# A change to a kernel

A Trainium2 kernel in Tile. Each change is traced through the code before it is run; then its result is given, and at the end why.

## The inputs

From the reference program:

~~~python
kernel_name = 'mk_flamingo_gated_d2_seqx_r4_b9f3e1'
~~~

The reference program's inputs, by name, type and shape:

~~~text
x: float32 [32, 112, 256]
ctx_512: float32 [32, 375, 128]
g_xattn: float32 [2]
g_ffn: float32 [2]
L0_xattn_Wq: float32 [256, 256]
L0_xattn_bq: float32 [256]
L0_xattn_Wk: float32 [128, 256]
L0_xattn_bk: float32 [256]
L0_xattn_Wv: float32 [128, 256]
L0_xattn_bv: float32 [256]
L0_xattn_Wo: float32 [256, 256]
L0_xattn_bo: float32 [256]
L0_ffn_wf: float32 [256, 256]
L0_ffn_uf: float32 [256, 256]
L0_ffn_bf: float32 [256]
L0_ffn_wi: float32 [256, 256]
L0_ffn_ui: float32 [256, 256]
L0_ffn_bi: float32 [256]
L0_ffn_wc: float32 [256, 256]
L0_ffn_uc: float32 [256, 256]
L0_ffn_bc: float32 [256]
L0_ffn_wo: float32 [256, 256]
L0_ffn_uo: float32 [256, 256]
L0_ffn_bo: float32 [256]
L0_ffn_in_c: float32 [256]
L1_xattn_Wq: float32 [256, 1024]
L1_xattn_Wk: float32 [128, 1024]
L1_xattn_Wv: float32 [128, 1024]
L1_xattn_Wo: float32 [1024, 256]
L1_xattn_bo: float32 [256]
L1_ffn_centroids: float32 [64, 256]
L1_ffn_expert_biases: float32 [64]
L1_ffn_Ws_up: float32 [256, 128]
L1_ffn_Ws_down: float32 [128, 256]
L1_ffn_W_up: float32 [64, 256, 128]
L1_ffn_W_down: float32 [64, 128, 256]
~~~

## The kernel

This version passes the check below. Parts that the changes do not touch are left out, as marked.

~~~python
from collections import deque
from contextlib import ExitStack
import concourse.bass as bass
import concourse.tile as tile
from concourse import mybir
from concourse._compat import with_exitstack
from concourse.masks import make_identity
F32 = mybir.dt.float32
F32R = mybir.dt.float32r
BF = mybir.dt.bfloat16
I32 = mybir.dt.int32
AF = mybir.ActivationFunctionType
ALU = mybir.AluOpType
AX = mybir.AxisListType
ET = mybir.EngineType
PSUM = bass.MemoryType.PSUM
DRAM = bass.MemoryType.DRAM
B, S, D = 32, 112, 256
# ... lines 19 to 21 left out
G = 4
NG = B // G
GT = G * S
INNER = 1024
E, F, TOPK = 64, 128, 8
# ... lines 27 to 30 left out
NT = (B * S * TOPK - E) // 128 + E
# ... lines 32 to 34 left out
NROW = 836
@with_exitstack
def flamingo_kernel(ctx: ExitStack, tc: tile.TileContext, a: dict, out: bass.AP):
    nc = tc.nc
    const = ctx.enter_context(tc.tile_pool(name="const", bufs=1))
    small = ctx.enter_context(tc.tile_pool(name="small", bufs=4))
    dram = ctx.enter_context(tc.tile_pool(name="dram", bufs=1, space=DRAM))
    ident = const.tile([128, 128], F32, tag="ident", name="ident")
    make_identity(nc, ident)
    cols = const.tile([128, 14], F32, tag="cols", name="cols")
    nc.sync.dma_start(cols, a["cols"])
    rows = const.tile([S, NROW], F32, tag="rows", name="rows")
    nc.scalar.dma_start(rows, a["rows"].partition_broadcast(S))
    tg = const.tile([S, 4], F32, tag="tg", name="tg")
    nc.scalar.activation(tg, rows[:, R_G : R_G + 4], AF.Tanh)
    xd = dram.tile([B, S, D], F32, tag="xd", name="xd")
    x2d = dram.tile([B, S, D], F32, tag="x2d", name="x2d")
    def inverse_std(var, n, tag):
        v = small.tile([S, n], F32, tag="rs_v", name=f"rs_v_{tag}")
# ... lines 54 to 75 stand in the diff
        if scale is None:
            nc.scalar.copy(hi, src)
            nc.vector.tensor_tensor(lo, src, hi.bitcast(F32), ALU.subtract)
        else:
            nc.scalar.activation(hi, src, AF.Copy, scale=scale)
            nc.vector.scalar_tensor_tensor(lo, src, scale, hi.bitcast(F32), ALU.mult, ALU.subtract)
    class Fill:
        def __init__(self, *names):
            self.queues = {n: deque() for n in names}
            self.order = deque(names)
        def add(self, name, pieces):
            self.queues[name].append(pieces)
        def one(self, name):
            q = self.queues[name]
            while q:
                try:
                    next(q[0])
                    return True
                except StopIteration:
                    q.popleft()
            return False
        def step(self, n=1, name=None):
            for _ in range(n):
                if name:
                    self.one(name)
                    continue
                for _ in range(len(self.order)):
                    self.order.rotate(-1)
                    if self.one(self.order[-1]):
                        break
        def drain(self, name=None):
            names = [name] if name else self.order
            while any(self.queues[m] for m in names):
                for m in names:
                    self.one(m)
# ... lines 111 to 115 left out
    line = const.tile([128, 128], F32, tag="line", name="line")
# ... lines 117 to 119 left out
    before = const.tile([S, S], BF, tag="before", name="before")
# ... lines 121 to 130 left out
    ybuf = dram.tile([B * S * TOPK, D], F32, tag="ybuf", name="ybuf")
    xTd = dram.tile([NG, 128, 2, GT], F32, tag="xTd", name="xTd")
# ... lines 133 to 143 left out
    def route(g, x4, pool, psum):
        mv, rstd = yield from row_stats(x4, f"e{g}")
        row = pool.tile([S, G, XR], F32, tag="row", name=f"row_{g}", bufs=2)
        for j in range(G):
            nc.vector.tensor_scalar(
                row[:, j, :D], x4[:, j, :], mv[:, j, 0:1], rstd[:, j : j + 1],
                ALU.subtract, ALU.mult,
# ... lines 151 to 170 left out
        rest = pool.tile([S, G, E], F32, tag="rest", name=f"rest_{g}")
# ... lines 172 to 175 left out
        nc.vector.tensor_tensor(
            biased, aff, rows[:, R_EB : R_EB + E].unsqueeze(1).to_broadcast([S, G, E]), ALU.add
        )
        for j in range(G):
            top = small.tile([S, TOPK], F32, tag="top", name=f"top_{g}_{j}")
            nc.vector.max(top, biased[:, j, :])
            nc.vector.match_replace(rest[:, j, :], top, biased[:, j, :], REPLACED)
            yield
        nc.vector.tensor_tensor(mask, rest, biased, ALU.not_equal)
# ... lines 185 to 187 left out
        def line_tile(name, dtype=F32, shape=(1, E), bufs=1):
            return small.tile(list(shape), dtype, tag=name, name=f"{name}_{g}", bufs=bufs)
# ... lines 190 to 196 left out
        nc.vector.tensor_scalar(up, routing["count"], 127.0, None, ALU.add)
# ... lines 198 to 205 left out
        nc.vector.tensor_tensor(new, routing["col"], col, ALU.subtract)
# ... lines 207 to 211 left out
        nc.vector.scalar_tensor_tensor(past, ti, end, past, ALU.is_ge, ALU.add)
# ... lines 213 to 216 left out
        nc.vector.tensor_scalar(m3[:, 0], blocks, 128.0, None, ALU.mult)
        nc.vector.tensor_copy(m3[:, 1], off)
        nc.vector.tensor_tensor(m3[:, 2], pc[:1, 3, :], routing["blocks"], ALU.subtract)
        nc.vector.scalar_tensor_tensor(m3[:, 2], m3[:, 2], 128.0, off, ALU.mult, ALU.subtract)
        has = line_tile("has")
        nc.vector.tensor_tensor(has, routing["blocks"], blocks, ALU.is_gt)
        nc.vector.tensor_tensor(has, has, m3[:, 2], ALU.mult)
        routing["off"] = line_tile("off", bufs=2)
        nc.vector.tensor_tensor(routing["off"], has, off, ALU.add)
# ... lines 226 to 230 left out
        nc.tensor.matmul(pr, before, mask, start=False, stop=False, **kw)
# ... lines 232 to 242 left out
        slot = pool.tile([S, G, E], F32, tag="rest", name=f"slot_{g}")
        by = [p3[:, i, :].unsqueeze(1).to_broadcast([S, G, E]) for i in range(3)]
        nc.vector.tensor_tensor(slot, rank, by[0], ALU.is_ge)
        nc.vector.tensor_tensor(slot, slot, by[2], ALU.mult)
        nc.vector.tensor_tensor(rank, rank, by[1], ALU.add)
        yield
        nc.vector.tensor_tensor(slot, slot, rank, ALU.add)
        nc.vector.scalar_tensor_tensor(slot, slot, 1.0, mask, ALU.add, ALU.mult)
# ... lines 251 to 255 left out
        for j in range(G):
            for k in range(TOPK):
                junk = small.tile([S, E], F32, tag="junk", name=f"junk_{g}_{j}_{k}", bufs=2)
                nc.vector.scalar_tensor_tensor(
                    junk, slot[:, j, :], row[:, j, C_POS + k : C_POS + k + 1], aff[:, j, :],
                    ALU.is_equal, ALU.mult, accum_out=w[:, j, k : k + 1],
# ... lines 262 to 265 left out
        nc.vector.tensor_scalar(w, w, 1.0, None, ALU.add)
        nc.vector.reciprocal(w, w)
        tot = small.tile([S, G], F32, tag="wtot", name=f"wtot_{g}")
        nc.vector.tensor_reduce(tot, w, AX.X, ALU.add)
        yield
        nc.vector.tensor_scalar(tot, tot, 1e-8, None, ALU.add)
        nc.vector.reciprocal(tot, tot)
        nc.vector.tensor_tensor(
            row[:, :, C_W : C_W + TOPK], w, tot.unsqueeze(2).to_broadcast([S, G, TOPK]), ALU.mult
        )
        pos = pool.tile([S, G, TOPK], I32, tag="pos", name=f"pos_{g}", bufs=2)
        nc.vector.tensor_scalar(pos, row[:, :, C_POS : C_POS + TOPK], -1.0, None, ALU.add)
        tc.keep_in_program_order(
            nc.vector.tensor_scalar(row[:, :, C_TOK], tok0, float(g * GT * TOPK), None, ALU.add)
        )
        yield
        for j in range(G):
            for k in range(TOPK):
                scatter(
                    "x", xbuf, bass.IndirectOffsetOnAxis(ap=pos[:, j, k : k + 1], axis=0),
                    row[:, j, :], None,
                )
            yield
    qkd = [dram.tile([4, 128, 2, G, DC], F32, tag=f"qkd{i}", name=f"qkd{i}") for i in range(2)]
    wvod = [dram.tile([128, NH, D], F32, tag=f"wvod{i}", name=f"wvod{i}") for i in range(2)]
    xTd0 = dram.tile([B, 128, 2, S], F32, tag="xTd0", name="xTd0")
    kd = [dram.tile([6, 2, 128, LKP], BF, tag=f"kd{i}", name=f"kd{i}") for i in range(2)]
# ... lines 293 to 298 stand in the diff
            pool = ph.enter_context(tc.tile_pool(name="a0", bufs=2))
            ps_s = ph.enter_context(tc.tile_pool(name="ps_s0", bufs=2, space=PSUM))
# ... lines 301 to 306 stand in the diff
            def load_x(g):
                x4s[g] = pool.tile([S, G, D], F32, tag="x4", name=f"x4_{g}", bufs=3)
                nc.sync.dma_start(x4s[g], a["x"][g * G : (g + 1) * G].rearrange("b s d -> s b d"))
            cTs = {}
            def load_context(b):
                raw = pool.tile([DC, LKP], F32, tag="raw", name=f"raw0_{b}", bufs=2)
                nc.sync.dma_start(raw, a["ctxT"][:, b, :])
                cT = [pool.tile([DC, LKP], F32R, tag=f"cT{i}", name=f"c0T{i}_{b}") for i in range(2)]
                nc.gpsimd.tensor_copy(cT[0], raw)
                nc.gpsimd.tensor_tensor(cT[1], raw, cT[0].bitcast(F32), ALU.subtract)
                cTs[b] = cT
            load_context(0)
            load_x(0)
            def weights(name, n, width, split_up, queue=nc.sync, pool=wp):
                raw = pool.tile([128, n, width], F32, tag=name, name=f"{name}_raw")
                queue.dma_start(raw, a[name].rearrange("(c p) m -> p c m", p=128))
                if not split_up:
                    return raw
                parts = [wp.tile([128, n, width], F32R, tag=f"{name}{i}", name=f"{name}_{i}") for i in range(2)]
                split(parts[0], parts[1], raw)
                return parts
            wk = weights("wk0", 1, D, True)
            wq = weights("wq0", 2, D, False)
# ... lines 330 to 338 stand in the diff
            qcols = wp.tile([128, 2], F32, tag="qcols", name="qcols")
            nc.vector.tensor_scalar(qcols, cols[:, C_BQ : C_BQ + 2], 0.25, None, ALU.mult)
            identb = wp.tile([S, S], BF, tag="identb", name="identb")
            nc.vector.tensor_copy(identb, ident[:S, :S])
            gbo = wp.tile([S, D], F32, tag="gbo0", name="gbo0")
            pb = psum([S, D], "pb")
            for c in range(2):
                bv = pool.tile([128, S], F32, tag="bv", name=f"bv{c}")
                nc.vector.tensor_scalar(
                    bv, ones[:, :S], cols[:, C_BV + c : C_BV + c + 1], None, ALU.mult
                )
                nc.tensor.matmul(pb, bv, wo[:, c, :], start=(c == 0), stop=(c == 1))
            nc.vector.tensor_tensor(gbo, pb, rows[:, R_BO0 : R_BO0 + D], ALU.add)
            nc.vector.tensor_scalar(gbo, gbo, tg[:, 0:1], None, ALU.mult)
            pad = wp.tile([128, XR], F32, tag="pad", name="pad")
            nc.vector.memset(pad, 0.0)
            nc.vector.memset(pad[:, C_TOK : C_TOK + 1], NONE)
            def clear(b):
                i0, i1 = b * NT // B, (b + 1) * NT // B
                tc.keep_in_program_order(
                    nc.sync.dma_start(
                        xbuf[i0 * 128 : i1 * 128].rearrange("(n p) r -> p n r", p=128),
                        pad.unsqueeze(1).to_broadcast([128, i1 - i0, XR]),
# ... lines 362 to 367 stand in the diff
                t = wp.tile([RP + 3, 8, LKP], BF, tag=f"kstack{i}", name=f"kstack{i}")
                nc.gpsimd.memset(t[RP:], 1.0)
                kbufs.append(t)
            kstacks, qstacks, vs = {}, {}, {}
            def three(hi_mid_lo, src, bias, name):
                p = hi_mid_lo
                n = src.shape[-1]
                rest = pool.tile([128, n], F32, tag=f"rest{n}", name=f"rest_{name}", bufs=1)
                nc.scalar.activation(p[0], src, AF.Identity, bias=bias)
                nc.vector.scalar_tensor_tensor(rest, src, bias, p[0], ALU.add, ALU.subtract)
                nc.vector.tensor_copy(p[1], rest)
                nc.vector.tensor_tensor(p[2], rest, p[1], ALU.subtract)
            def stack_keys(b, half):
                t = kbufs[(2 * b + half) % NK]
                nc.sync.dma_start(
                    t[:RP].rearrange("p h n -> p (h n)"),
                    kd[b % 2][:, half].rearrange("s (d h) n -> s d (h n)", h=8),
# ... lines 385 to 395 left out
            def keys_values(b):
                cT = cTs.pop(b)
# ... lines 398 to 409 left out
                    yield
                for s0, n in ((0, 3), (3, 2), (5, 1)):
                    nc.sync.dma_start(
                        kd[b % 2][s0 : s0 + n].rearrange("s c p n -> p (s c) n"),
                        kp[:, :n].rearrange("p s c n -> p (s c) n"),
                    )
                v_ = pool.tile([128, NKC, D], F32, tag="v", name=f"v_{b}", bufs=3)
                for k0, k1 in ((0, 2), (2, 3)):
                    pv = psum([128, k1 - k0, D], f"pv_{b}_{k0}")
                    n = CH[k0]
                    for kc in range(k0, k1):
                        for i, (u, v) in enumerate(((0, 0), (0, 1), (1, 0))):
                            nc.tensor.matmul(
                                pv[:n, kc - k0], cT[u][:, kc * 128 : kc * 128 + n], wv[v][:, 0, :],
                                start=(i == 0), stop=(i == 2),
                            )
# ... lines 426 to 442 stand in the diff
                    for j in range(G):
                        nc.tensor.transpose(
                            pt[:, j * S : (j + 1) * S], xn[:, j, c * 128 : (c + 1) * 128],
                            ident[:S, :S],
                        )
                    nc.scalar.copy(xT[:, c, :], pt)
                    yield
                qp = pool.tile([128, 2, 3, GT], BF, tag="qp", name=f"qp_{g}", bufs=1)
                for c in range(2):
                    pq = psum([128, GT], f"pq0_{g}_{c}")
                    for kc in range(2):
                        nc.tensor.matmul(
                            pq, wq[:, kc, c * 128 : (c + 1) * 128], xT[:, kc, :],
# ... lines 456 to 469 stand in the diff
                    state[:, m, :], ones[:, :S], cols[:, C_INC + m : C_INC + m + 1], 2.0,
# ... lines 471 to 493 stand in the diff
                        nc.tensor.transpose(
                            pt[:, j, c, :], xn[:, j, c * 128 : (c + 1) * 128], ident[:S, :S]
                        )
                nc.vector.tensor_copy(xT, pt)
                for j in range(2):
                    nc.sync.dma_start(xTd0[t0 + j], xT[:, j])
                yield
                def advance(gates, c, new):
                    nc.vector.scalar_tensor_tensor(
                        gates[:, 0, :], gates[:, 1, :], 1.0, gates[:, 0, :], ALU.add, ALU.mult
                    )
                    nc.vector.scalar_tensor_tensor(
                        gates[:, 2, :], gates[:, 2, :], 1.0, c, ALU.add, ALU.mult
                    )
                    nc.vector.scalar_tensor_tensor(
                        new, gates[:, 2, :], 0.5, gates[:, 0, :], ALU.mult, ALU.add
                    )
                pending = None
                for j in range(2):
                    t = t0 + j
                    c = rec["c"]
                    new = rp.tile([128, 2, S], F32, tag="c", name=f"c_{t}", bufs=2)
                    for m in range(2):
                        pg = ps_g.tile([128, 3, S], F32, tag="g", name=f"pg_{t}_{m}")
                        for q in range(3):
                            cs = slice(q * D + m * 128, q * D + m * 128 + 128)
                            for k in range(2):
                                nc.tensor.matmul(
                                    pg[:, q, :], wg[:, k, cs], xT[:, j, k, :],
# ... lines 523 to 527 left out
                        for q in range(3):
                            cs = slice(q * D + m * 128, q * D + m * 128 + 128)
                            for k in range(2):
                                nc.tensor.matmul(
                                    pg[:, q, :], ug[:, k, cs], c[:, k, :],
                                    start=False, stop=(q == 2 and k == 1), skip_group_check=True,
                                )
                        if m:
                            rec["c"] = new
                        gates = rp.tile([128, 3, S], F32, tag="gates", name=f"gates_{t}_{m}", bufs=2)
# ... lines 538 to 586 left out
                            nc.sync.dma_start(
                                wvod[i][:, 4 * hg + odd : 4 * hg + 4 : 2], f[i].bitcast(F32)
                            )
            nmaxs, pus, pTs, accs = {}, {}, {}, {}
            def scores(b, h):
                half = h // 8
                if h % 8 == 0:
                    nmaxs[b, half] = small.tile([S, 8], F32, tag="nmax", name=f"nmax0_{b}_{half}")
                ps = ps_s.tile([S, LKP], F32, tag="s", name=f"ps0_{b}_{h}")
                nc.tensor.matmul(
                    ps, qstacks[b, half][:RP, h % 8], kstacks[b, half][:RP, h % 8],
                    start=True, stop=True,
                )
                nc.vector.tensor_reduce(
                    nmaxs[b, half][:, h % 8 : h % 8 + 1], ps[:, :LKV], AX.X, ALU.max, negate=True
                )
            def maxima(b, half):
# ... lines 604 to 614 stand in the diff
                nc.scalar.copy(mT, pm)
                for s in range(3):
                    nc.sync.dma_start(
                        qstacks[b, half][RP + s : RP + s + 1],
                        mT[8 * s : 8 * s + 8],
                    )
            def exponentials(b, hq, kc):
                half = hq // 2
                n = CH[kc]
                n1 = min(LKP - kc * 128, 128)
                pt = ps_t.tile([128, GT], F32, tag="t", name=f"pt0_{b}_{hq}_{kc}")
                for j in range(4):
                    h = hq % 2 * 4 + j
                    nc.tensor.matmul(
                        pt[:n1, j * S : (j + 1) * S],
                        kstacks[b, half][:, h, kc * 128 : kc * 128 + n1],
                        qstacks[b, half][:, h], start=True, stop=True,
# ... lines 632 to 635 left out
                if kc == 1:
                    accs[b, hq] = pool.tile([128, GT], F32, tag="acc", name=f"acc_{b}_{hq}", bufs=5)
                    nc.gpsimd.tensor_tensor(accs[b, hq], pTs[b, hq, 0], pT, ALU.add)
                elif kc == 2:
                    nc.gpsimd.tensor_tensor(accs[b, hq][:n], accs[b, hq][:n], pT[:n], ALU.add)
            def attend(b, half, kc):
# ... lines 642 to 652 left out
                for q in range(2):
                    pTs.pop((b, 2 * half + q, kc))
            def finish(b):
                u = pool.tile([128, 4, S], F32, tag="usb", name=f"usb_{b}", bufs=1)
                nc.scalar.copy(u, pus.pop(b).rearrange("p a r s -> p (a r) s"))
                pz = psum([128, GT], f"pz_{b}")
                for q in range(4):
                    nc.tensor.matmul(
                        pz[32 * q : 32 * q + 32], ones[:, :32], accs.pop((b, q)),
# ... lines 662 to 670 left out
                inv = small.tile([S, NH], F32, tag="inv", name=f"inv0_{b}")
# ... lines 672 to 682 left out
                for r in range(2):
                    nc.vector.tensor_tensor(
                        o[:, :, :, r], puT[:, :, r, :, r],
                        invs[:, :, :, r].unsqueeze(3).to_broadcast([S, 2, 4, 16]), ALU.mult,
                    )
                yield
                yield
                poT = psum([128, 2, S], f"poT_{b}")
                of = o.rearrange("s a i r d -> s a (i r d)")
                for c in range(2):
                    nc.tensor.transpose(poT[:, c], of[:, c], ident[:S, :S])
                oT = pool.tile([128, 2, S], F32, tag="oT", name=f"oT_{b}", bufs=1)
                nc.scalar.copy(oT, poT)
                yield
                po = psum([S, D], f"po0_{b}")
                for c in range(2):
                    nc.tensor.matmul(po, oT[:, c], wo[:, c, :], start=(c == 0), stop=(c == 1))
                xb = x4s[b // G][:, b % G, :]
# ... lines 701 to 711 stand in the diff
                stack_queries(0, half)
            load_context(2)
            run(keys_values(1))
            for half in range(2):
                stack_keys(1, half)
                stack_queries(1, half)
            load_x(1)
            for h in range(16):
# ... lines 720 to 725 stand in the diff
            for b in range(B):
                clear(b)
                if b + 3 < B:
                    load_context(b + 3)
                if b + 2 < B:
# ... lines 731 to 746 stand in the diff
                    if s % 2 and s > 1:
                        attend(b, half if s % 6 > 1 else 0, kc - 1 if s % 6 > 1 else 2)
                    if s == 1 and b:
                        attend(b - 1, 1, 2)
                        later.append(finish(b - 1))
                    if s % 6 == 5 and b + 1 < B:
                        later.append(maxima(b + 1, half))
# ... lines 754 to 759 stand in the diff
                        if b % G == 2:
                            fill.drain("queries")
                        for i in range(2):
                            stack_keys(b + 2, i)
                            stack_queries(b + 2, i)
            attend(B - 1, 1, 2)
            for it in later:
# ... lines 767 to 776 stand in the diff
            return rest, rec
    def recurrence_output(g, pool, psum, w, x4):
        wot, cterm = w
        xT = pool.tile([128, G, 2, S], F32, tag="xn", name=f"xTo_{g}", bufs=1)
        nc.sync.dma_start(xT, xTd0[g * G : (g + 1) * G].rearrange("b p c s -> p b c s"))
        for j in range(G):
            po = psum([S, D], f"ph_{g}_{j}")
            for k in range(2):
                nc.tensor.matmul(po, xT[:, j, k, :], wot[:, k, :], start=(k == 0), stop=(k == 1))
            h = pool.tile([S, D], F32, tag="h0", name=f"h0_{g}_{j}", bufs=1)
            nc.vector.tensor_tensor(h, po, cterm, ALU.add)
            nc.scalar.activation(h, h, AF.Tanh)
            nc.vector.scalar_tensor_tensor(
                x4[:, j, :], h, tg[:, 2:3], x4[:, j, :], ALU.mult, ALU.add
            )
            yield
    def attention1(rest, rec, rec_pools):
        with ExitStack() as ph:
            wp = ph.enter_context(tc.tile_pool(name="wvo", bufs=1))
            wvo = [wp.tile([128, NH, D], F32R, tag=f"wvo{i}", name=f"wvo{i}") for i in range(2)]
            gbo = wp.tile([S, D], F32, tag="gbo", name="gbo")
            nc.vector.tensor_scalar(gbo, rows[:, R_BO1 : R_BO1 + D], tg[:, 1:2], None, ALU.mult)
            wot = wp.tile([128, 2, D], F32, tag="wot", name="wot")
            cterm = wp.tile([S, D], F32, tag="cterm", name="cterm")
            cpool = ph.enter_context(tc.tile_pool(name="c1", bufs=2))
            xgs, xTs, cts, qks, qs = {}, {}, {}, {}, {}
            def context(b):
                raw = cpool.tile([DC, LKP], F32, tag="rawT", name=f"rawT_{b}", bufs=1)
                nc.sync.dma_start(raw, a["ctxT"][:, b, :])
                rawn = cpool.tile([KC, NKC, DC], F32, tag="rawN", name=f"rawN_{b}", bufs=1)
# ... lines 807 to 809 left out
                for t, r in ((cT, raw), (cN, rawn)):
                    nc.gpsimd.tensor_copy(t[0], r)
                    nc.gpsimd.tensor_tensor(t[1], r, t[0].bitcast(F32), ALU.subtract)
                cts[b] = (cT, cN)
            def load_x(g):
                xgs[g] = cpool.tile([S, G, D], F32, tag="xg", name=f"xg_{g}")
# ... lines 816 to 822 left out
            uot = cpool.tile([128, 2, D], F32, tag="qk0", name="uot")
            nc.sync.dma_start(uot, a["uot"].rearrange("(c p) m -> p c m", p=128))
            nc.vector.tensor_scalar(uot, uot, 0.5, None, ALU.mult)
# ... lines 826 to 832 left out
            rest()
            cfin = wp.tile([128, 2, S], F32, tag="cfin", name="cfin")
            nc.vector.tensor_copy(cfin, rec["c"])
            rec_pools.close()
            pool = ph.enter_context(tc.tile_pool(name="a1", bufs=2))
            rpool = ph.enter_context(tc.tile_pool(name="route", bufs=1))
            ps_s = ph.enter_context(tc.tile_pool(name="ps_s", bufs=3, space=PSUM))
            ps_t = ph.enter_context(tc.tile_pool(name="ps_t", bufs=2, space=PSUM))
            ps_m = ph.enter_context(tc.tile_pool(name="ps_m", bufs=1, space=PSUM))
            ps_o = ph.enter_context(tc.tile_pool(name="ps_o", bufs=1, space=PSUM))
            def psum_t(shape, name):
                return ps_t.tile(shape, F32, tag="t", name=name)
            fill = deque()
            def step(n=1):
                for _ in range(n):
                    while fill:
                        try:
                            next(fill[0])
                            break
                        except StopIteration:
                            fill.popleft()
            def prepare(g):
                x4 = xgs[g]
                yield from recurrence_output(g, pool, psum_t, (wot, cterm), x4)
                mv, rstd = yield from row_stats(x4, f"a{g}")
                xn = pool.tile([S, G, D], F32, tag="xn", name=f"xn_{g}", bufs=1)
                for j in range(G):
                    nc.vector.tensor_scalar(
                        xn[:, j, :], x4[:, j, :], mv[:, j, 0:1], rstd[:, j : j + 1],
                        ALU.subtract, ALU.mult,
                    )
                    yield
                nc.gpsimd.tensor_tensor(
                    x4, x4, gbo.unsqueeze(1).to_broadcast([S, G, D]), ALU.add
                )
                xT = [pool.tile([128, 2, GT], F32R, tag=f"xT{i}", name=f"xT{i}_{g}") for i in range(2)]
                for c in range(2):
                    pt = psum_t([128, GT], f"ptn_{g}_{c}")
                    for j in range(G):
                        nc.tensor.transpose(
                            pt[:, j * S : (j + 1) * S], xn[:, j, c * 128 : (c + 1) * 128],
# ... lines 874 to 878 left out
            def queries(k, j):
                w, xT = qks[k], xTs[k // 4]
                pq = ps_m.tile([128, GT], F32, tag="m", name=f"pq_{k}_{j}")
                n = 0
                for u, v in ((0, 0), (0, 1), (1, 0)):
                    for c in range(2):
                        nc.tensor.matmul(
                            pq, w[u][:, c, j, :], xT[v][:, c, :], start=(n == 0), stop=(n == 5)
                        )
                        n += 1
                q = [pool.tile([128, GT], F32R, tag=f"q{i}", name=f"q{i}_{k}_{j}", bufs=7) for i in range(2)]
                split(q[0], q[1], pq)
                qs[k, j] = q
            po = {}
            class Item:
                def __init__(self, n):
# ... lines 895 to 898 left out
                    self.nmax = small.tile([S, 4], F32, tag="nmax", name=f"nmax_{n}")
                    self.tot = small.tile([S, 4], F32, tag="tot", name=f"tot_{n}")
                    self.inv = small.tile([S, 4], F32, tag="inv", name=f"inv_{n}")
                    self.pT = {}
                def scores(self, j):
# ... lines 904 to 908 left out
                    nc.vector.tensor_reduce(
                        self.nmax[:, j : j + 1], ps[:, :LKV], AX.X, ALU.max, negate=True
                    )
                    nc.scalar.activation(
                        self.p[:, j, :LKV], ps[:, :LKV], AF.Exp,
                        bias=self.nmax[:, j : j + 1], accum_out=self.tot[:, j : j + 1],
                    )
                def normalise(self, j0):
                    js = slice(j0, j0 + 2)
                    nc.vector.reciprocal(self.inv[:, js], self.tot[:, js])
                    nc.vector.tensor_scalar(
                        self.p[:, j0, :LKV], self.p[:, j0, :LKV], self.inv[:, j0 : j0 + 1],
                        None, ALU.mult,
# ... lines 922 to 949 left out
                def output(self):
# ... lines 951 to 963 left out
                    if self.hg == 3:
                        xb = xgs[self.g][:, self.b4, :]
                        nc.vector.scalar_tensor_tensor(xb, o, tg[:, 1:2], xb, ALU.mult, ALU.add)
                        if self.b4 == 3:
# ... lines 968 to 971 left out
                            fill.append(route(self.g, xgs[self.g], rpool, psum_t))
# ... lines 973 to 975 left out
            nc.vector.tensor_tensor(cterm, pc, rows[:, R_BOF : R_BOF + D], ALU.add)
            for _ in prepare(0):
                pass
            for j in range(4):
                queries(0, j)
# ... lines 981 to 985 left out
            N = 16 * NG
            for n in range(N):
                it, prev = items[n], items.pop(n - 1, None)
                nx = items[n + 1] = Item(n + 1) if n + 1 < N else None
                g, hg, b4, k = it.g, it.hg, it.b4, it.k
                if b4 == 0 and k + 1 < 4 * NG:
                    load_qk(k + 1)
                if hg == 1 and b4 == 0 and g + 1 < NG:
                    load_x(g + 1)
                if hg == 2 and b4 == 0 and g + 1 < NG:
                    fill.appendleft(prepare(g + 1))
                if n % 16 >= 12 and it.b + 5 < B:
# ... lines 998 to 1003 left out
                step(2)
                it.transpose(0)
                it.transpose(1)
                if k + 1 < 4 * NG and b4 < 3:
                    queries(k + 1, b4)
                    if b4 == 2:
                        queries(k + 1, 3)
# ... lines 1011 to 1014 left out
                step(1)
# ... lines 1016 to 1019 left out
                step(1)
# ... lines 1021 to 1024 left out
            while fill:
                step()
    def experts():
        with ExitStack() as ph:
            wp = ph.enter_context(tc.tile_pool(name="we", bufs=1))
            resident = ExitStack()
            w = resident.enter_context(tc.tile_pool(name="wres", bufs=1)).tile(
# ... lines 1032 to 1036 left out
            sh = wp.tile([S, B, D], F32, tag="sh", name="sh")
# ... lines 1038 to 1045 left out
            nc.vector.tensor_scalar(slot1, slot1, 1.0, None, ALU.add)
            wcol = wp.tile([1, NT], I32, tag="wcol", name="wcol")
            ps_t = ph.enter_context(tc.tile_pool(name="ps_te", bufs=2, space=PSUM))
            ps_u = ph.enter_context(tc.tile_pool(name="ps_u", bufs=3, space=PSUM))
            ps_y = ph.enter_context(tc.tile_pool(name="ps_y", bufs=3, space=PSUM))
# ... lines 1051 to 1062 left out
            with tc.tile_pool(name="sh", bufs=2) as pool:
                for g in range(NG):
# ... lines 1065 to 1070 left out
            def column(i, engine):
                return nc.values_load(
                    wcol[:1, i : i + 1], engines=(engine,), min_val=0, max_val=(E - 1) * 512,
# ... lines 1074 to 1084 left out
            def transpose(i, pool):
                t = tiles[i]
                t["wu"] = pool.tile([128, 2, F], F32, tag="wu", name=f"wu_{i}")
                nc.scalar.copy(
                    t["wu"].rearrange("p c f -> p (c f)"),
                    wflat[:, bass.ds(column(i, ET.Activation), 2 * F)],
# ... lines 1091 to 1096 left out
            def up(i, pool):
# ... lines 1098 to 1108 left out
                for m, src in enumerate((xr[:, C_W : C_W + TOPK], k8)):
                    nc.vector.scalar_tensor_tensor(
                        junk[:, m], xr[:, C_POS : C_POS + TOPK], slot1[:, i : i + 1], src,
                        ALU.is_equal, ALU.mult, accum_out=t["wd"][:, m : m + 1],
                    )
                t["to"] = pool.tile([128, 1], I32, tag="to", name=f"to_{i}", bufs=8)
                nc.vector.tensor_scalar(
                    t["to"], t["wd"][:, 1:2], xr[:, C_TOK : C_TOK + 1], None, ALU.add
                )
            def down(i, pool):
                t = tiles.pop(i)
                py = ps_y.tile([128, D], F32, tag="y", name=f"py_{i}")
                nc.tensor.matmul(
                    py, t["h"], wflat[:, bass.ds(column(i, ET.PE) + 2 * F, D)], start=True, stop=True
# ... lines 1123 to 1126 left out
                else:
                    nc.vector.tensor_scalar(y, py, t["wd"][:, 0:1], None, ALU.mult)
                scatter(
                    "y", ybuf, bass.IndirectOffsetOnAxis(ap=t["to"], axis=0), y, None,
                    bounds_check=B * S * TOPK - 1, oob_is_err=False,
                )
            with tc.tile_pool(name="e", bufs=3) as pool:
# ... lines 1134 to 1147 left out
            with tc.tile_pool(name="ec", bufs=4) as pool:
                for b in range(B):
                    if b % G == 0:
                        g = b // G
                        x4 = pool.tile([S, G, D], F32, tag="x4", name=f"x4c_{g}", bufs=2)
                        nc.sync.dma_start(
                            x4, x2d[g * G : (g + 1) * G].rearrange("b s d -> s b d")
                        )
                    yb = pool.tile([S, TOPK, D], F32, tag="yb", name=f"yb_{b}")
                    (nc.sync if b % 2 else nc.scalar).dma_start(
                        yb,
                        ybuf[b * S * TOPK : (b + 1) * S * TOPK].rearrange("(s k) d -> s k d", k=TOPK),
                    )
                    yr = pool.tile([S, D], F32, tag="yr", name=f"yr_{b}", bufs=2)
                    nc.vector.tensor_reduce(yr, yb.rearrange("s k d -> s d k"), AX.X, ALU.add)
                    nc.vector.tensor_tensor(yr, yr, sh[:, b, :], ALU.add)
                    xb = x4[:, b % G, :]
                    nc.vector.scalar_tensor_tensor(xb, yr, tg[:, 3:4], xb, ALU.mult, ALU.add)
                    if b % G == G - 1:
                        nc.gpsimd.dma_start(
                            out[g * G : (g + 1) * G].rearrange("b s d -> s b d"), x4
                        )
# ... lines 1170 to 1177 stand in the diff
    import numpy as np
    import concourse.bacc as bacc
    from concourse.bass_utils import run_bass_kernel_spmd as run
    i = {k: np.asarray(v) for k, v in inputs.items()}
    def col(*names):
        return [i[n].reshape(2, 128).T for n in names]
    turned = np.arange(D).reshape(2, 8, 16).transpose(0, 2, 1).reshape(D)
    ctxT = np.zeros((DC, B, LKP), np.float32)
    ctxT[:, :, :LKV] = i["ctx_512"].transpose(2, 0, 1)
    arrays = {
        "x": i["x"],
        "ctxT": ctxT,
        "ctx": i["ctx_512"],
        "cols": np.concatenate(
            [i[n][turned].reshape(2, 128).T for n in ("L0_xattn_bq", "L0_xattn_bk")]
            + col("L0_xattn_bv", "L0_ffn_in_c",
                "L0_ffn_bc", "L0_ffn_bi", "L0_ffn_bf"), 1),
        "rows": np.concatenate(
# ... lines 1196 to 1200 left out
        "wo0": i["L0_xattn_Wo"],
        "wg": np.concatenate([i["L0_ffn_wc"].T, i["L0_ffn_wi"].T, i["L0_ffn_wf"].T], 1),
        "ug": np.concatenate([i["L0_ffn_uc"].T, i["L0_ffn_ui"].T, i["L0_ffn_uf"].T], 1),
# ... lines 1204 to 1222 left out
    out = nc.dram_tensor("out", (B, S, D), F32, kind="ExternalOutput").ap()
    with tile.TileContext(nc) as tc:
        flamingo_kernel(tc, aps, out)
    return run(nc, [arrays], core_ids=[0]).results[0]["out"]
~~~

## The check

Each version is built for the chip and then run in the instruction-level simulator with its race detector on. The run must end, and the outputs must be finite and agree with the reference within bounds. A version can fail by a data race, a semaphore race, a deadlock, NaN or inf, wrong values, a read of memory that it has not written, or a refusal by the build. The simulator fills memory that was never written with NaN and refuses most reads of bytes that still belong to an earlier tile. Tile gives a tile its slot at its first write; tiles of one tag take their slots in the order in which the code first writes them, while other ready work may be reordered; a deadlock over slots is found when the kernel is built.

## Change 1, to the kernel above

~~~diff
--- before.py
+++ after.py
@@ -54,22 +54,33 @@
         y = small.tile([S, n], F32, tag="rs_y", name=f"rs_y_{tag}")
         t = small.tile([S, n], F32, tag="rs_t", name=f"rs_t_{tag}")
         nc.vector.tensor_scalar(v, var, EPS, None, ALU.add)
+        yield
         nc.vector.tensor_scalar(t.bitcast(I32), v.bitcast(I32), 1, None, ALU.logical_shift_right)
+        yield
         nc.vector.tensor_scalar(y.bitcast(I32), t.bitcast(I32), -1, MAGIC, ALU.mult, ALU.add)
+        yield
         for _ in range(3):
             nc.vector.tensor_tensor(t, y, y, ALU.mult)
+            yield
             nc.vector.scalar_tensor_tensor(t, t, -0.5, v, ALU.mult, ALU.mult)
+            yield
             nc.vector.scalar_tensor_tensor(y, t, 1.5, y, ALU.add, ALU.mult)
+            yield
         return y
-    def row_stats(x4, tag, at_once=1):
+    def at_once(steps):
+        while True:
+            try:
+                next(steps)
+            except StopIteration as e:
+                return e.value
+    def row_stats(x4, tag):
         mv = small.tile([S, G, 2], F32, tag="mv", name=f"mv_{tag}")
         for j in range(G):
             st = small.tile([S, 6], F32, tag="bn", name=f"bn_{tag}_{j}")
             nc.vector.bn_stats(st, x4[:, j, :])
             nc.vector.bn_aggr(mv[:, j, :], st)
-            if (j + 1) % at_once == 0:
-                yield
-        rstd = inverse_std(mv[:, :, 1], G, tag)
+            yield
+        rstd = at_once(inverse_std(mv[:, :, 1], G, tag))
         yield
         return mv, rstd
     def split(hi, lo, src, scale=None):
@@ -293,6 +304,8 @@
     qd = [dram.tile([2, 6, 128, GT], BF, tag=f"qd{i}", name=f"qd{i}") for i in range(2)]
     RP = 96
     CH = (128, 128, LKV - 256)
+    MANUAL = {ET.PE}
+    PM = 4
     def layer0(rp, ps_g):
         with ExitStack() as ph:
             wp = ph.enter_context(tc.tile_pool(name="w0", bufs=1))
@@ -301,6 +314,8 @@
             ps_t = ph.enter_context(tc.tile_pool(name="ps_t0", bufs=2, space=PSUM))
             ps_m = ph.enter_context(tc.tile_pool(name="ps_m0", bufs=2, space=PSUM))
             ps_u = ph.enter_context(tc.tile_pool(name="ps_u0", bufs=1, space=PSUM))
+            order = ph.enter_context(ExitStack())
+            order.enter_context(tc.manual_schedule(engines=MANUAL))
             def psum(shape, name, dtype=F32):
                 return ps_m.tile(shape, dtype, tag="m", name=name)
             x4s = {}
@@ -330,9 +345,9 @@
             nc.vector.tensor_scalar(wq, wq, 0.25, None, ALU.mult)
             wv = weights("wv0", 1, D, True)
             load_context(1)
-            wo = weights("wo0", 2, D, False, nc.scalar)
-            wg = weights("wg", 2, 3 * D, False, nc.scalar, rp)
-            ug = weights("ug", 2, 3 * D, False, nc.scalar, rp)
+            wo = weights("wo0", 2, D, False)
+            wg = weights("wg", 2, 3 * D, False, nc.sync, rp)
+            ug = weights("ug", 2, 3 * D, False, nc.sync, rp)
             nc.vector.tensor_scalar(ug, ug, 0.5, None, ALU.mult)
             hcols = rp.tile([128, 14], F32, tag="hcols", name="hcols")
             nc.vector.tensor_scalar(hcols, cols, 0.5, None, ALU.mult)
@@ -362,6 +377,28 @@
                     )
                 )
             fill = Fill("keys", "recurrence", "queries", "fold")
+            between = Fill("maxima", "rows", "steps")
+            def betweens(n):
+                for _ in range(n):
+                    for name in between.order:
+                        between.one(name)
+            def normed(x, n, tag, xn):
+                mv = small.tile([S, n, 2], F32, tag=f"mv{n}", name=f"mv_{tag}")
+                st = small.tile([S, n, 6], F32, tag=f"bn{n}", name=f"bn_{tag}")
+                for j in range(n):
+                    nc.vector.bn_stats(st[:, j], x(j))
+                    if j:
+                        nc.vector.bn_aggr(mv[:, j - 1, :], st[:, j - 1])
+                    yield
+                nc.vector.bn_aggr(mv[:, n - 1, :], st[:, n - 1])
+                yield
+                rstd = yield from inverse_std(mv[:, :, 1], n, tag)
+                for j in range(n):
+                    nc.vector.tensor_scalar(
+                        xn[:, j, :], x(j), mv[:, j, 0:1], rstd[:, j : j + 1],
+                        ALU.subtract, ALU.mult,
+                    )
+                    yield
             NK = 6
             kbufs = []
             for i in range(NK):
@@ -426,17 +463,16 @@
                     nc.scalar.copy(v_[:n, k0:k1], pv[:n])
                     yield
                 vs[b] = v_
+            xns = {}
+            def query_rows(g):
+                xn = pool.tile([S, G, D], F32, tag="xn", name=f"xn0_{g}", bufs=1)
+                x4 = x4s[g]
+                yield from normed(lambda j: x4[:, j, :], G, f"q{g}", xn)
+                xns[g] = xn
             def queries(g):
                 x4 = x4s[g]
-                mv, rstd = yield from row_stats(x4, f"q{g}", 4)
-                xn = pool.tile([S, G, D], F32, tag="xn", name=f"xn0_{g}", bufs=1)
-                for j in range(G):
-                    nc.vector.tensor_scalar(
-                        xn[:, j, :], x4[:, j, :], mv[:, j, 0:1], rstd[:, j : j + 1],
-                        ALU.subtract, ALU.mult,
-                    )
+                xn = xns.pop(g)
                 nc.gpsimd.tensor_tensor(x4, x4, gbo.unsqueeze(1).to_broadcast([S, G, D]), ALU.add)
-                yield
                 xT = pool.tile([128, 2, GT], F32, tag="xT", name=f"x0T_{g}", bufs=1)
                 for c in range(2):
                     pt = psum([128, GT], f"ptq_{g}_{c}")
@@ -456,14 +492,12 @@
                             start=(kc == 0), stop=(kc == 1),
                         )
                     three([qp[:, c, i] for i in range(3)], pq, qcols[:, c : c + 1], f"q{g}_{c}")
-                    yield
-                for s0, n, i in ((0, 3, 0), (3, 2, 1), (5, 1, 2)):
-                    for c in range(2):
+                    for s0, n, i in ((0, 3, 0), (3, 2, 1), (5, 1, 2)):
                         nc.sync.dma_start(
                             qd[g % 2][c, s0 : s0 + n].rearrange("s p n -> p s n"),
                             qp[:, c, i].unsqueeze(1).to_broadcast([128, n, GT]),
                         )
-                yield
+                    yield
             state = wp.tile([128, 2, S], F32, tag="c0", name="c0")
             for m in range(2):
                 nc.vector.tensor_scalar(
@@ -471,23 +505,17 @@
                     ALU.mult, ALU.mult,
                 )
             rec = {"c": state}
+            rns = {}
+            def step_rows(t0):
+                xn = pool.tile([S, 2, D], F32, tag="xnr", name=f"xnr_{t0}", bufs=2)
+                x4 = x4s[t0 // G]
+                yield from normed(lambda j: x4[:, (t0 + j) % G, :], 2, f"r{t0}", xn)
+                rns[t0] = xn
             def recur(t0):
-                mv = small.tile([S, 2, 2], F32, tag="mvr", name=f"mvr_{t0}")
-                for j in range(2):
-                    st = small.tile([S, 6], F32, tag="bn", name=f"bnr_{t0}_{j}")
-                    nc.vector.bn_stats(st, x4s[t0 // G][:, (t0 + j) % G, :])
-                    nc.vector.bn_aggr(mv[:, j, :], st)
-                yield
-                rstd = inverse_std(mv[:, :, 1], 2, f"r{t0}")
-                yield
-                xn = pool.tile([S, 2, D], F32, tag="xnr", name=f"xnr_{t0}", bufs=1)
+                while t0 not in rns:
+                    yield
+                xn = rns.pop(t0)
                 xT = rp.tile([128, 2, 2, S], F32, tag="xTr", name=f"xTr_{t0}", bufs=2)
-                for j in range(2):
-                    nc.vector.tensor_scalar(
-                        xn[:, j, :], x4s[t0 // G][:, (t0 + j) % G, :], mv[:, j, 0:1],
-                        rstd[:, j : j + 1], ALU.subtract, ALU.mult,
-                    )
-                yield
                 pt = psum([128, 2, 2, S], f"ptr_{t0}")
                 for j in range(2):
                     for c in range(2):
@@ -604,11 +632,19 @@
                 nmax = nmaxs.pop((b, half))
                 n3 = small.tile([S, 3, 8], BF, tag="n3", name=f"n3_{b}_{half}")
                 rest = small.tile([S, 8], F32, tag="nrest", name=f"nrest_{b}_{half}")
-                nc.vector.tensor_copy(n3[:, 0], nmax)
-                nc.vector.tensor_tensor(rest, nmax, n3[:, 0], ALU.subtract)
-                nc.vector.tensor_copy(n3[:, 1], rest)
-                nc.vector.tensor_tensor(n3[:, 2], rest, n3[:, 1], ALU.subtract)
-                yield
+                def parts():
+                    nc.vector.tensor_copy(n3[:, 0], nmax)
+                    yield
+                    nc.vector.tensor_tensor(rest, nmax, n3[:, 0], ALU.subtract)
+                    yield
+                    nc.vector.tensor_copy(n3[:, 1], rest)
+                    yield
+                    nc.vector.tensor_tensor(n3[:, 2], rest, n3[:, 1], ALU.subtract)
+                    yield
+                between.add("maxima", parts())
+                for _ in range(PM):
+                    yield
+                between.drain("maxima")
                 pm = psum([24, S], f"pm_{b}_{half}", BF)
                 nc.tensor.transpose(pm, n3.rearrange("p s h -> p (s h)"), identb)
                 mT = pool.tile([24, S], BF, tag="mT", name=f"mT_{b}_{half}")
@@ -701,11 +737,13 @@
                 nc.vector.scalar_tensor_tensor(xb, po, tg[:, 0:1], xb, ALU.mult, ALU.add)
                 nc.sync.dma_start(xd[b], xb)
                 if b % 2 and b < B - 1:
+                    between.add("steps", step_rows(b - 1))
                     fill.add("recurrence", recur(b - 1))
             def run(it):
                 for _ in it:
                     pass
             run(keys_values(0))
+            run(query_rows(0))
             run(queries(0))
             for half in range(2):
                 stack_keys(0, half)
@@ -720,6 +758,7 @@
                 scores(0, h)
                 if h % 8 == 7:
                     run(maxima(0, h // 8))
+            run(query_rows(1))
             later = deque()
             fill.add("fold", fold())
             PLAN = ("keys",) * 4 + ("queries",) * 2
@@ -731,16 +770,19 @@
                     fill.add("keys", keys_values(b + 2))
                 if b % G == 2 and b // G + 2 < NG:
                     load_x(b // G + 2)
-                if b % G == 2 and b // G + 2 < NG or b == 0:
-                    fill.add("queries", queries(b // G + 2 if b else 1))
+                if b % G == 3 and b // G + 2 < NG:
+                    between.add("rows", query_rows(b // G + 2))
+                if b % G == 0 and b // G + 1 < NG:
+                    fill.add("queries", queries(b // G + 1))
                 h = 0
                 for s in range(12):
                     half, kc, q = s // 6, s % 6 // 2, s % 2
                     exponentials(b, 2 * half + q, kc)
-                    if b + 1 < B:
-                        for _ in range((2, 1, 1)[s % 3]):
+                    for _ in range((2, 1, 1)[s % 3]):
+                        if b + 1 < B:
                             scores(b + 1, h)
                             h += 1
+                        betweens(1)
                     for it in list(later):
                         if next(it, True):
                             later.remove(it)
@@ -754,6 +796,8 @@
                     queue = ("recurrence", PLAN[s // 2])[s % 2]
                     if queue == "queries" and not fill.queues[queue]:
                         queue = "fold"
+                    elif queue == "queries" and s == 9 and b % G == 0:
+                        between.drain("rows")
                     fill.step(1, queue)
                     if s == 7 and b + 2 < B:
                         fill.drain("keys")
@@ -767,10 +811,11 @@
                 run(it)
             run(finish(B - 1))
             fill.drain("fold")
+            between.drain()
+            run(step_rows(B - 2))
             last = recur(B - 2)
-            for _ in range(4):
-                fill.step(1, "recurrence")
-                next(last)
+            fill.step(1, "recurrence")
+            next(last)
             def rest():
                 fill.drain()
                 run(last)
@@ -1170,8 +1215,7 @@
     rec_pools = ExitStack()
     rp = rec_pools.enter_context(tc.tile_pool(name="rec", bufs=1, side="right"))
     ps_g = rec_pools.enter_context(tc.tile_pool(name="ps_g", bufs=1, space=PSUM, side="right"))
-    with tc.manual_schedule(engines={ET.PE}):
-        rest, rec = layer0(rp, ps_g)
+    rest, rec = layer0(rp, ps_g)
     attention1(rest, rec, rec_pools)
     experts()
 def kernel(**inputs):
~~~

### Trace

1. Hunks, in the diff's order.
 - `inverse_std` becomes a generator (tags `rs_v`, `rs_y`, `rs_t`, pool `small`, bufs=4). `at_once` becomes a driver function, and `row_stats` loses its third argument.
 - `MANUAL = {ET.PE}` and `PM = 4` are new. `manual_schedule` moves inside `layer0`, on a nested `ExitStack`.
 - `wo0`, `wg` and `ug` load through `nc.sync`.
 - `between` (queues maxima, rows, steps), `betweens` and `normed` are new, with tags `mv4`, `bn4`, `mv2`, `bn2` in `small`.
 - `queries` splits into `query_rows` (tag `xn`, bufs=1) and `queries`. The `qd` DMAs move into the loop over c.
 - `recur` splits into `step_rows` (tag `xnr`, bufs 1 to 2) and a `recur` that yields until `rns` holds its key.
 - `maxima` hands its four vector operations to `between`.
 - `finish` adds `step_rows`. The main loop gets a new plan for rows and queries.
 - The tail drains `between` and advances `last` once instead of four times.
 - The `with` around `layer0` goes.

2. Generators. Does any caller receive a generator where a tile is meant? `row_stats` uses `rstd = at_once(inverse_std(...))`, which returns `e.value`, the tile `y`. `normed` uses `yield from`, which also gives `y`. The printed callers of `row_stats` (`route`, `prepare`) pass two arguments. Closed.

3. Interleaved `inverse_std`. The rows and steps queues each advance only their head, so at most two calls are open at once, each holding one `v`, one `y` and one `t` out of four slots. Each tile is written before it is read: `v` by the add, `t` by the shift, `y` by the MAGIC operation. Widths 4 and 2 share a tag that is sized to the maximum. Closed.

4. `normed` operands. For n=4, `bn_stats` writes `st[:, 0]`, yields, writes `st[:, 1]`, aggregates 0, and so on; the last `bn_aggr` takes n-1. All four `mv` rows are filled before `mv[:, :, 1]` is read. `st[:, j]` is [S, 6] as before. These are SBUF operands starting at partition 0, so no two inputs start in different quadrants. Closed.

5. Query schedule. `run(query_rows(0))` precedes `run(queries(0))`, and `query_rows(1)` runs after `load_x(1)` and before the loop. At b=0, `queries(1)` is added. "queries" is stepped only at s=9 and 11, so `xns.pop(1)` succeeds. At b=2 `load_x(2)` is issued and at b=3 `query_rows(2)` is added. At b=4 `queries(2)` is added, and at s=9 `between.drain("rows")` comes before `fill.step`, so `xns.pop(2)` succeeds. The last case is `load_x(7)` at b=22, rows at b=23, queries at b=24; at b=27 the test 6+2<8 fails, and at b=28 the test 7+1<8 fails. No pop misses its key.

6. Is `queries(2)` finished before its readers? `queries` has four yields, stepped at s=9 and 11 of b=4 and b=5. At b=6 `fill.drain("queries")` stands before `stack_queries(8)`. For g=1, the drain at b=2 stands before `stack_queries(4)`. `qd[g % 2]` was last read for group g-2 at b=1 when g=2, and is rewritten from b=4. `xn` (bufs=1) is written for g=2 from b=4, after the transposes of g=1 have been traced. Closed.

7. Order on x4. The `gbo` add in `queries(g)` is traced after all reads of `query_rows(g)`. It also precedes `finish` for that group: g=2 is added at b=4, `finish(8)` comes at b=9. Slots: `x4_3` is loaded at b=6 into the slot of `x4_0`, whose last reader is `step_rows(2)`, added by `finish(3)` during b=4. It needs 18 calls (2+1 statistics, 12 root steps, 2 normalisations, then the end), and one b gives 16. If it ends at s=0 of b=6, the DMA merely waits for vector work that depends on nothing behind it. Closed.

8. Maxima. `maxima(b+1, 0)` is appended at s=5. Its steps at s=6 to 9 consume the four yields, and at s=10 it drains the parts, transposes and issues the three DMAs. `exponentials(b+1, ...)` for half 0 starts at s=0 of the next b. `maxima(b+1, 1)` is appended at s=11, steps at s=0 to 3 and writes at s=4; half 1 is first read at s=6. In the prologue `run(maxima(0, ...))` has no `betweens`, yet `between.drain("maxima")` traces all four operations before `n3` is read. The scores of a half number 2+1+1+2+1+1=8 by s=5, so `nmax` is full. `drain` runs `parts`, never `maxima` itself, so no generator is re-entered. Closed.

9. Can `while t0 not in rns: yield` spin for ever? The only drain that reaches "recurrence" is `fill.drain()` in `rest`; the others name keys, queries or fold. Before it come `between.drain()` and `run(step_rows(B - 2))`, so every key exists. `finish` adds the steps entry together with the `recur` entry. Closed.

10. Pools a0 and ps_m0 close when `layer0` returns, while `rest` runs later. `recur` takes `psum` and reads `xnr` only before its first yield beyond the wait. `last = recur(30)` passes that point with its single `next`, its key having just been set. What of `recur(28)`? It is added in b=30 by `finish(29)`. If `recur(26)` were still at the head at the single `fill.step`, `recur(28)` would start inside `rest` with a closed pool.
 `recur(26)` is added in b=28, and its rows are complete by s=0 of b=30 at the latest. The even s of b=30 and b=31 give 12 steps. With k yields in the gate part, partly left out, it needs 1+k. The earlier form needed 4+k at 12 steps per pair over 15 pairs; were k above 8, its backlog would have grown and reached the closed pool. So 1+k is at most 9. Index 28 is then at the head, ready after `between.drain()` at the latest, and past its transposes after the final step at the latest. Closed.

11. `xnr` with two slots and `xTr` with two: at the tail 28 and 30 are live and 26 is done. PE program order puts the transposes of t before those of the entry two later, whose vector write needs their slot, and vector is not in `MANUAL`, so likely no slot cycle appears.

12. `manual_schedule` scope. `order` is entered after the pools, before any matmul of `layer0`, and closes first. `rest` was outside before too. The weight loads write their own tiles once, so the queue change moves only timing.

13. Space. `xnr` grows by 2 KiB per partition in layer 0; `small` grows by under 1 KiB throughout (bn4 384 B, bn2 about 256 B, mv4 and mv2 about 256 B, less mvr). Many allocations are left out, so the total cannot be formed. PSUM tags are unchanged. This stays a small open risk.

14. Weighing: no step reached a failure. The riskiest new access is the late start of `recur(28)` against the closing pools, closed by `between.drain()` followed by `fill.step(1, "recurrence")` and the count in step 10. The forecast is that the version passes, with unseen SBUF room as the main doubt.

Verdict before the run: it passes the check (chance of passing: 83 in 100).

### Result

The version passed the check.

## Why change 1 passed

A near version deadlocked:

~~~text
DeadlockException: Deadlock detected!
Tile pg_28_1_11598 (needed by I-11599, InstMatmult from kernel.py::549) is waiting for a slot of tag 'g' of pool 'ps_g' (bufs=1); all of that tag's slots are held by pg_30_0_11591.
Tile qk0_1_12015 (needed by I-12017, InstDMACopy from kernel.py::866) is waiting for a slot of tag 'qk0' of pool 'c1' (bufs=2); all of that tag's slots are held by qk0_0_11675, uot_11671.
Tile qk1_2_12402 (needed by I-12404, InstDMACopy from kernel.py::866) is waiting for a slot of tag 'qk1' of pool 'c1' (bufs=2); all of that tag's slots are held by qk1_0_11676, qk1_1_12016.
[cut]
~~~

From that version to this one:

~~~diff
--- before.py
+++ after.py
@@ -815,7 +815,6 @@
             run(step_rows(B - 2))
             last = recur(B - 2)
-            for _ in range(4):
-                fill.step(1, "recurrence")
-                next(last)
+            fill.step(1, "recurrence")
+            next(last)
             def rest():
                 fill.drain()
~~~

The tail is the easiest place to break. `pg` has tag "g" in `ps_g` with `bufs=1`, and `recur(28)` and `recur(30)` are both open there. `rest` runs `fill.drain()` before `run(last)`, so all remaining work of 28 is traced before the remaining work of 30. In the near version's loop 30 already holds `pg` half used when 28 is stepped again, and its remaining matmuls come, in the PE order that `manual_schedule` fixes, after the first write of `pg_28_1`, which waits for that slot.

The old `recur` had four yields up to and including the one after its transposes. Four steps therefore stopped just short of the gates. The new one has a single yield there once its rows exist, so four `next(last)` calls run on into the gate part. The near version's message shows this: `pg_28_1_11598` waits while `pg_30_0_11591` holds every slot. The `qk0` and `qk1` waits listed after it are likely consequences.

In this version `next(last)` runs once, after `run(step_rows(B - 2))`. It traces the transposes, the copy and the `xTd0` stores, then yields before any `pg`. The transposes read `xnr` from `pool` and write a `psum` tile, which the copy reads; both pools close with `layer0`, so one advance is also needed. The deciding rule is that of `manual_schedule` with `MANUAL = {ET.PE}`: a PE instruction that waits for a slot holds up everything written after it on PE, here the matmuls that must run before `pg_30_0` gives up its slot. The message itself names only the waiting tile and the holder of the slot. The exact gate yield is in lines left out.

On a chip. No chip run of this version is shown, and a pass in the simulator leaves that open.

The trace in hindsight. The forecast was right. Step 10 decided it: it showed that the single `next` takes 30 past `psum` and `xnr` before the pools close. It covered only the danger of advancing too little. The danger of advancing too far, into the one-slot tag "g", was never tested; step 11 examined `xnr` and `xTr`, and step 13 said only that PSUM tags are unchanged. One detail of step 6 is wrong: `queries(2)` spends its two advances of b=4 on the transposes, so `qd` is rewritten from b=5, not b=4. The step's conclusion stands. Step 10's bound on k rests on left-out lines, and step 7's harmless wait for the x4 slot is a guess about order. The result settles that the build finds no slot deadlock and that the space left open in step 13 suffices.

To carry over. When yields are removed from a generator that is advanced a fixed number of times, recount where each advance stops. Check both that it has passed its last use of pools about to close and that it has not taken a single-slot tile that another open generator must write first.
